# A change to a kernel

A Trainium2 kernel in raw Bass. Each change is traced through the code before it is run; then its result is given, and at the end why.

## The inputs

The reference program's inputs, by name, type and shape:

~~~text
L0_attn_x: float32 [4, 1024, 128]
L0_attn_qkv_w: float32 [128, 16, 192]
L0_attn_qkv_b: float32 [16, 192]
L0_attn_out_w: float32 [16, 64, 128]
L0_attn_out_b: float32 [128]
L0_ffn_w_gate: int32 [384, 128]
L0_ffn_w_up: int32 [384, 128]
L0_ffn_w_down: int32 [128, 384]
L1_attn_ln_w: float32 [128]
L1_attn_ln_b: float32 [128]
L1_attn_w_slow: float32 [128, 3088]
L1_attn_w_out: float32 [1024, 128]
L1_ffn_Wg: float32 [128, 8]
L1_ffn_W1: float32 [8, 128, 256]
L1_ffn_b1: float32 [8, 256]
L1_ffn_W2: float32 [8, 256, 128]
L1_ffn_b2: float32 [8, 128]
~~~

## The kernel

This version passes the check below. Parts that the changes do not touch are left out, as marked.

~~~python
from contextlib import ExitStack
import concourse.bass as bass
from concourse import mybir
F32 = mybir.dt.float32
F32R = mybir.dt.float32r
BF16 = mybir.dt.bfloat16
I32 = mybir.dt.int32
ALU = mybir.AluOpType
ACT = mybir.ActivationFunctionType
AX = mybir.AxisListType
P = 128
E = 128
B, S = 4, 1024
ROWS = S // P
H, D = 16, 64
PAIRS = H // 2
HID = 384
NHID = HID // P
X, XH, NXB = 8, 256, 2
TOP = 2
QG = 2
GB = ROWS // QG
EPS = 1e-5
# ... lines 24 to 30 stand in the diff
def flips_before(qb):
    return qb if qb < GB else GB + 2 * (qb - GB)
def block_kernel(nc, x, qkv_w, qkv_b, out_w, out_b, w_gate, w_up, w_down, ln_w, ln_b, w_slow, w_out,
                 Wg, W1, b1, W2, b2, out):
    top = ExitStack()
    with top:
        def sem(name):
            return top.enter_context(nc.semaphore(name))
# ... lines 39 to 42 left out
        pair = [psum("pair0", [P, 1024]), psum("pair1", [P, 1024])]
# ... lines 44 to 48 left out
        columns = sbuf("columns", [P, COLUMNS])
        minus_half = sbuf("minus_half", [P, ROWS])
        eps = sbuf("eps", [P, ROWS])
        slow_sb = sbuf("slow_sb", [P, 3, H * D])
        beta_w = sbuf("beta_w", [P, H])
        wout_sb = sbuf("wout_sb", [P, PAIRS, E])
# ... lines 55 to 57 left out
        kept = pair, flip, accum, misc, x1, ident, columns, minus_half, eps
        late = slow_sb, beta_w, wout_sb, wg_sb, b2_sb, late_loaded
        layer0(nc, sem, sbuf, kept, x, qkv_w, qkv_b, out_w, out_b, w_gate, w_up, w_down, ln_w, ln_b,
               w_slow, w_out, Wg, b1, b2, late)
        layer1(nc, sem, sbuf, kept, W1, W2, late, out)
# ... lines 63 to 69 stand in the diff
            return sbuf(name, shape, dt, ctx)
        ident_bf = sb("ident_bf", [P, P], BF16)
        mask = sb("mask", [P, P], BF16)
        stage = sb("stage", [COLUMNS, P])
        outb_bc = sb("outb_bc", [P, E])
        bv_bc = sb("bv_bc", [P, H * D])
        outw_sb = sb("outw_sb", [P, PAIRS, E])
# ... lines 77 to 79 left out
        xn_all = sb("xn_all", [P, B, ROWS, E])
        xn = sb("xn", [P, ROWS, E])
        xnT = sb("xnT", [P, S])
# ... lines 83 to 93 stand in the diff
        recip = sb("recip", [P, 2 * GB])
        recip_x = sb("recip_x", [P, 2 * GB, D])
        recip_T = sb("recip_T", [P, 512])
        probs = sb("probs", [P, 2, 2, S])
        probs_T = sb("probs_T", [P, 2, ROWS, 512])
        att_T = sb("att_T", [P, PAIRS, S])
        act_gate = sb("act_gate", [P, S])
        hid_T = sb("hid_T", [P, NHID, S])
        raw = att_T[:, 0:2, :].rearrange("p a b -> p (a b)").bitcast(I32)[:, 0:3 * HID] \
# ... lines 103 to 109 stand in the diff
        x_loaded, pair_loaded, q_scaled = sem("x_loaded"), sem("pair_loaded"), sem("q_scaled")
        ident_made, mask_made, const_step = sem("ident_made"), sem("mask_made"), sem("const_step")
        ints_scaled, setup_flipped, setup_copied = sem("ints_scaled"), sem("setup_flipped"), sem("setup_copied")
        bq_scaled, dve_step = sem("bq_scaled"), sem("dve_step")
        var_ready, rstd_ready, pool_step = sem("var_ready"), sem("rstd_ready"), sem("pool_step")
# ... lines 115 to 121 stand in the diff
        flip0_kept, flip1_kept = sem("flip0_kept"), sem("flip1_kept")
        recip_step, recip_ready = sem("recip_step"), sem("recip_ready")
        recip_flipped, recipT_kept = sem("recip_flipped"), sem("recipT_kept")
        pv_ready, att_kept = sem("pv_ready"), sem("att_kept")
        gate_ready, up_ready, silu_ready, hid_kept = sem("gate_ready"), sem("up_ready"), sem("silu_ready"), sem("hid_kept")
# ... lines 127 to 133 stand in the diff
            half = 512 * (qb % 2) if qb < GB else 0
            return slice(half, half + P * (qb + 1))
        with nc.Block() as block:
            @block.sync
            def _(sp):
                with sp.Fori(0, B) as b:
                    sp.dma_start(x1[:, bass.ds(b, 1), :, :].rearrange("p a r e -> p (a r) e"), x_v[b]).then_inc(x_loaded, 16)
                for w, src in enumerate((w_gate, w_up)):
                    sp.dma_start(raw[:, w, :].rearrange("p (j e) -> p j e", j=NHID),
# ... lines 143 to 151 stand in the diff
                sp.dma_start(bv_bc[:].rearrange("p (h d) -> p h d", h=H),
                             qkv_b[:, 2 * D:3 * D].unsqueeze(0).broadcast_to([P, H, D])).then_inc(small_loaded, 16)
                with sp.Fori(0, B) as b:
# ... lines 155 to 162 stand in the diff
                pool.memset(ident[:], 0.0).then_inc(const_step, 1)
                pool.wait_ge(const_step, 1)
                pool.affine_select(out=ident[:], in_=ident[:], compare_op=ALU.not_equal, fill=1.0, base=0,
                                   pattern=[[-1, P]], channel_multiplier=1).then_inc(ident_made, 1)
                pool.memset(minus_half[:], -0.5).then_inc(const_step, 1)
                pool.memset(mask[:], 0.0).then_inc(const_step, 1)
                pool.wait_ge(const_step, 3)
                pool.affine_select(out=mask[:], in_=mask[:], compare_op=ALU.is_ge, fill=MASKED, base=0,
                                   pattern=[[-1, P]], channel_multiplier=1).then_inc(mask_made, 1)
                pool.wait_ge(ident_made, 1)
                pool.tensor_copy(ident_bf[:], ident[:]).then_inc(mask_made, 1)
                for b in range(B):
                    pool.wait_ge(var_ready, b + 1)
                    pool.tensor_tensor(rstd[:, b, :], mv[:, b, :, 1], eps[:], ALU.add).then_inc(pool_step, 1)
                    pool.wait_ge(pool_step, b + 1)
                    pool.tensor_tensor(rstd[:, b, :], rstd[:, b, :], minus_half[:], ALU.pow).then_inc(rstd_ready, 1)
                with pool.Fori(0, B) as b:
                    pool.wait_ge(xn_ready, b + 1)
                    pool.wait_ge(xn_flipped1, b + CREDIT)
                    pool.wait_ge(consts_made, 2)
# ... lines 183 to 191 stand in the diff
                                       x1[:, bass.ds(b, 1), :, :].rearrange("p a r e -> p (a r) e"),
                                       outb_bc[:].unsqueeze(1).broadcast_to([P, ROWS, E]), ALU.add).then_inc(xob_ready, 1)
            @block.scalar
            def _(act):
# ... lines 196 to 207 stand in the diff
                    act.activation(probs[:, h, qb % 2, 0:P * (qb + 1)], pair[h][:, columns_of(qb)], ACT.Exp,
                                   bias=neg_max[:, i:i + 1], accum_out=row_sum[:, i:i + 1]).then_inc(probs_ready, 1)
                def keep_flip(it, qb, h):
                    g, key0 = group(qb)
                    lo = 0 if g == 0 else GB
                    act.wait_ge(flipped1, it * FLIPS + flips_before(qb) + (h if g else 0) + 1)
                    at = P * (qb % GB)
                    act.activation(probs_T[:, h, key0 + lo:key0 + qb + 1, at:at + P],
                                   flip[1][:, 0:P * (qb + 1 - lo)].rearrange("p (k q) -> p k q", q=P),
                                   ACT.Copy).then_inc(flip1_kept, 1)
                def keep_recip(it, g):
                    act.wait_ge(recip_flipped, it * QG + g + 1 + CREDIT)
                    act.wait_ge(att_kept, it * QG + g + CREDIT)
                    act.activation(recip_T[:], misc[:], ACT.Copy).then_inc(recipT_kept, 1)
                def begin(it):
                    for qb in range(2):
                        for h in range(2):
                            softmax(it, qb, h)
                def unit(it, n, more):
                    for qb in range(2):
                        keep_flip(it, qb, 1)
# ... lines 229 to 251 stand in the diff
                act.wait_ge(ints_loaded, 48)
                act.dma_start(outw_sb[:], out_w.rearrange("(n h) d e -> (h d) n e", h=2)).then_inc(outw_loaded, 16)
                slow_v = w_slow.rearrange("e (h f) -> e h f", h=H)
                for c in range(3):
                    act.dma_start(slow_sb[:, c, :].rearrange("p (h d) -> p h d", h=H),
                                  slow_v[:, :, c * D:(c + 1) * D]).then_inc(late_loaded, 16)
                act.dma_start(beta_w[:].unsqueeze(2), slow_v[:, :, 3 * D:3 * D + 1],
                              allow_slow_non_contiguous=True).then_inc(late_loaded, 16)
                act.dma_start(wout_sb[:], w_out.rearrange("(n p) e -> p n e", p=P)).then_inc(late_loaded, 16)
                act.dma_start(wg_sb[:], Wg).then_inc(late_loaded, 16)
                act.dma_start(b2_sb[:], b2).then_inc(late_loaded, 16)
# ... lines 263 to 271 stand in the diff
                        act.activation(act_gate[:], pair[0][:], ACT.Silu).then_inc(silu_ready, 1)
                    begin(b * PAIRS)
                    with act.Fori(0, PAIRS - 1) as n:
                        unit(b * PAIRS + n, n, True)
                    unit(b * PAIRS + PAIRS - 1, PAIRS - 1, False)
            @block.vector
            def _(dve):
                dve.sem_inc(flip0_kept, CREDIT)
                dve.sem_inc(att_kept, CREDIT)
                dve.sem_inc(hid_kept, CREDIT)
                dve.sem_inc(x1_kept, CREDIT)
                dve.memset(zero[:], 0.0).then_inc(consts_made, 1)
                dve.memset(scale_row[:], SCALE).then_inc(consts_made, 1)
# ... lines 285 to 298 left out
                with dve.Fori(0, B) as b:
                    dve.wait_ge(rstd_ready, b + 1)
                    for r in range(ROWS):
                        last = dve.tensor_scalar(xn_all[:, bass.ds(b, 1), r, :].rearrange("p a e -> p (a e)"),
                                                 x1[:, bass.ds(b, 1), r, :].rearrange("p a e -> p (a e)"),
                                                 mv[:, bass.ds(b, 1), r, 0:1].rearrange("p a e -> p (a e)"),
                                                 rstd[:, bass.ds(b, 1), r:r + 1].rearrange("p a e -> p (a e)"),
                                                 ALU.subtract, ALU.mult)
                    last.then_inc(xn_ready, 1)
                dve.wait_ge(setup_flipped, 1)
                dve.tensor_copy(gate_T[:], pair[0][:, 0:HID]).then_inc(setup_copied, 1)
                dve.tensor_copy(up_T[:], pair[0][:, HID:2 * HID]).then_inc(setup_copied, 1)
                dve.tensor_copy(down_T[:], pair[1][:, 0:HID]).then_inc(setup_copied, 1)
                dve.tensor_copy(columns[:], pair[1][:, 512:512 + COLUMNS]).then_inc(setup_copied, 1)
                dve.wait_ge(setup_copied, 4)
# ... lines 314 to 326 stand in the diff
                    dve.tensor_reduce(out=neg_max[:, i:i + 1], in_=pair[h][:, columns_of(qb)], axis=AX.X,
                                      op=ALU.max, negate=True).then_inc(max_ready, 1)
                def keep_flip(it, qb, h):
                    g, key0 = group(qb)
                    hi = qb + 1 if g == 0 else GB
                    dve.wait_ge(flipped0, it * FLIPS + flips_before(qb) + (h if g else 0) + 1)
                    at = P * (qb % GB)
                    dve.tensor_copy(probs_T[:, h, key0:key0 + hi, at:at + P],
                                    flip[0][:, 0:P * hi].rearrange("p (k q) -> p k q", q=P)).then_inc(flip0_kept, 1)
                def invert(it, g):
                    dve.wait_ge(probs_ready, it * SCORES + 2 * GB * (g + 1) + CREDIT)
                    dve.wait_ge(recip_flipped, it * QG + g + CREDIT)
                    dve.reciprocal(recip[:], row_sum[:, 2 * GB * g:2 * GB * (g + 1)]).then_inc(recip_step, 1)
                    dve.wait_ge(recip_step, it * QG + g + 1)
                    dve.tensor_copy(recip_x[:], recip[:].unsqueeze(2).broadcast_to([P, 2 * GB, D])).then_inc(recip_ready, 1)
                def normalise(it, n, g):
                    dve.wait_ge(recipT_kept, it * QG + g + 1 + CREDIT)
                    dve.wait_ge(pv_ready, it * QG + g + 1)
                    dve.tensor_tensor(att_T[:, bass.ds(n, 1), 512 * g:512 * (g + 1)].rearrange("p a q -> p (a q)"),
                                      accum[:], recip_T[:], ALU.mult).then_inc(att_kept, 1)
                def first_maxima(it):
                    for qb in range(2):
                        for h in range(2):
                            maximum(it, qb, h)
                def keep_values(it, n, half):
                    if half == 0:
                        dve.wait_ge(low_weighed, it + CREDIT)
                    dve.wait_ge(v_made, 2 * it + half + 1 + CREDIT)
                    dve.tensor_tensor(v_sb[:, GB * half:GB * (half + 1), :],
                                      (flip[0], misc)[half][:].rearrange("p (r d) -> p r d", r=GB),
                                      bv_bc[:, bass.ds(n * 2 * D, 2 * D)].unsqueeze(1).broadcast_to([P, GB, 2 * D]),
                                      ALU.add).then_inc(v_kept, 1)
                def unit(it, n, more):
                    for qb in range(2):
                        keep_flip(it, qb, 0)
# ... lines 362 to 388 stand in the diff
                    if more:
                        keep_values(it + 1, n + 1, 1)
                def add_branches(b, f):
                    dve.wait_ge(xob_ready, b + 1)
                    dve.wait_ge(branch_ready, 2 * b + f + 1)
                    rows = x1[:, bass.ds(b, 1), GB * f:GB * (f + 1), :].rearrange("p a r e -> p (a r e)")
                    dve.tensor_tensor(rows, flip[f][:], rows, ALU.add).then_inc(x1_kept, 1)
                def batch(b, first):
                    dve.wait_ge(xn_flipped0, b + 1)
# ... lines 398 to 406 stand in the diff
                        dve.wait_ge(silu_ready, b * NHID + j + 1)
                        dve.wait_ge(up_ready, b * NHID + j + 1)
                        dve.tensor_tensor(hid_T[:, j, :], pair[1][:], act_gate[:], ALU.mult).then_inc(hid_kept, 1)
                        if j:
                            keep_values(b * PAIRS, 0, j - 1)
                    first_maxima(b * PAIRS)
                    with dve.Fori(0, PAIRS - 1) as n:
                        unit(b * PAIRS + n, n, True)
                    unit(b * PAIRS + PAIRS - 1, PAIRS - 1, False)
# ... lines 416 to 421 left out
            def _(pe):
                pe.sem_inc(v_made, CREDIT)
                pe.sem_inc(low_weighed, CREDIT)
                pe.sem_inc(xn_flipped1, CREDIT)
# ... lines 426 to 432 stand in the diff
                for j in range(NHID):
                    pe.transpose(pair[1][:, j * P:(j + 1) * P], raw_f[:, 2, j * P:(j + 1) * P], ident[:])
# ... lines 435 to 446 stand in the diff
                    if half:
                        pe.wait_ge(recipT_kept, it * QG + CREDIT)
                    for r in range(GB):
                        last = pe.matmul((flip[0], misc)[half][:, P * r:P * (r + 1)],
# ... lines 451 to 472 stand in the diff
                    todo = [(h, at0, 0, qb + 1)] if qb < GB else [(0, at0 + h, 0, GB), (1, at0 + h, GB, qb + 1)]
                    for f, before, lo, hi in todo:
                        pe.wait_ge((flip0_kept, flip1_kept)[f], before)
                        for k in range(lo, hi):
                            last = pe.transpose(flip[f][:, P * (k - lo):P * (k - lo + 1)],
                                                probs[:, h, qb % 2, P * k:P * (k + 1)], ident[:])
                        last.then_inc((flipped0, flipped1)[f], 1)
                def flip_recip(it, g):
# ... lines 481 to 483 left out
                    else:
                        pe.wait_ge(recipT_kept, it * QG + 1 + CREDIT)
                    for qb in range(GB):
# ... lines 487 to 489 left out
                def weigh(it, g, lo, hi):
                    keys, key0 = GB * (g + 1), group(g * GB)[1]
                    if lo == 0:
                        done = it * FLIPS + flips_before(GB * (g + 1)) + CREDIT
                        pe.wait_ge(flip0_kept, done)
                        pe.wait_ge(flip1_kept, done)
                        pe.wait_ge(att_kept, it * QG + g + CREDIT)
                    for k in range(lo, hi):
                        at = P * max(0, k - GB * g)
                        for h in range(2):
                            last = pe.matmul(accum[D * h:D * (h + 1), at:512], lhsT=v_sb[:, k, D * h:D * (h + 1)],
                                             rhs=probs_T[:, h, key0 + k, at:512], start=k == 0, stop=k == keys - 1)
                    if hi == keys:
                        last.then_inc(pv_ready, 1)
                    elif g:
# ... lines 505 to 543 stand in the diff
                        first_scores(it + 1)
                        project_values(it + 1, 0)
                    weigh(it, 1, GB, 2 * GB)
                    if more:
                        project_values(it + 1, 1)
                def sum_branches(b, lo, hi):
                    for r in range(lo, hi):
                        dst = flip[r // GB][:, P * (r % GB):P * (r % GB + 1)]
                        for n in range(PAIRS):
                            pe.matmul(dst, lhsT=att_T[:, n, P * r:P * (r + 1)], rhs=outw_sb[:, n, :], start=n == 0, stop=False)
                        for j in range(NHID):
                            last = pe.matmul(dst, lhsT=hid_T[:, j, P * r:P * (r + 1)], rhs=down_T[:, P * j:P * (j + 1)],
                                             start=False, stop=j == NHID - 1)
                        if r % GB == GB - 1:
                            last.then_inc(branch_ready, 1)
                def batch(b, first):
                    pe.wait_ge(xn_placed, b + 1)
                    if not first:
                        pe.wait_ge(probs_ready, b * PAIRS * SCORES + CREDIT)
                    for r in range(ROWS):
                        last = pe.transpose(pair[0][:, P * r:P * (r + 1)], xn[:, r, :], ident[:])
                        if r == GB - 1:
                            last.then_inc(xn_flipped0, 1)
                    last.then_inc(xn_flipped1, 1)
                    if not first:
                        pe.wait_ge(outw_loaded, 16)
                        pe.wait_ge(att_kept, b * PAIRS * QG + CREDIT)
                        sum_branches(b - 1, 0, GB)
# ... lines 572 to 589 stand in the diff
                                pe.wait_ge(hid_kept, b * NHID + j + CREDIT)
                            for half in range(2):
                                last = pe.matmul(pair[h][:, 512 * half:512 * (half + 1)], lhsT=w_T[:, P * j:P * (j + 1)],
                                                 rhs=xnT[:, 512 * half:512 * (half + 1)], start=True, stop=True)
                            last.then_inc((gate_ready, up_ready)[h], 1)
                        if j:
                            if j == 1:
                                pe.wait_ge(x1_kept, 2 * b + CREDIT)
                            project_values(b * PAIRS, j - 1)
                    pe.wait_ge(silu_ready, (b + 1) * NHID)
                    pe.wait_ge(hid_kept, (b + 1) * NHID + CREDIT)
                    first_scores(b * PAIRS)
                    with pe.Fori(0, PAIRS - 1) as n:
                        unit(b * PAIRS + n, True)
                    unit(b * PAIRS + PAIRS - 1, False)
# ... lines 605 to 607 left out
                pe.wait_ge(att_kept, B * PAIRS * QG + CREDIT)
                sum_branches(B - 1, 0, ROWS)
# ... lines 610 to 616 stand in the diff
    PRODS = 2 * B - 1
    SUMS = B - 1
# ... lines 619 to 622 left out
    with ctx:
        def sb(name, shape, dt=F32):
            return sbuf(name, shape, dt, ctx)
        w1_sb = sb("w1_sb", [P, X, XH])
        w2_sb = sb("w2_sb", [P, X, NXB, E])
# ... lines 628 to 644 left out
        score = sb("score", [P, B, X])
# ... lines 646 to 661 left out
        outs_T = sb("outs_T", [P, PAIRS, P])
        hid = sb("hid", [P, 2, NXB, B * P])
# ... lines 664 to 684 left out
        def rows_of(t):
            return x1[:, :, bass.ds(t, 1), :].rearrange("p s a e -> p s (a e)")
        def row_of(t, s):
            return x1[:, s, bass.ds(t, 1), :].rearrange("p a e -> p (a e)")
# ... lines 689 to 693 left out
        with nc.Block() as block:
            @block.sync
            def _(sp):
                sp.dma_start(w1_sb[:], W1.rearrange("x e h -> e x h")).then_inc(experts_loaded, 16)
                sp.dma_start(w2_sb[:], W2.rearrange("x (j p) e -> p x j e", p=P)).then_inc(experts_loaded, 16)
                with sp.Fori(0, ROWS) as t:
                    sp.wait_ge(fin_ready, t + 1)
                    sp.dma_start(out_v[t], rows_of(t)).then_inc(stored, 16)
                sp.wait_ge(stored, 16 * ROWS)
            @block.gpsimd
            def _(pool):
# ... lines 705 to 708 left out
                def deviation(t, mv, rstd, ready, step, done):
                    pool.wait_ge(ready, t + 1)
                    pool.tensor_tensor(rstd[:], mv[:, :, 1], eps[:, 0:B], ALU.add).then_inc(varn_step, 1)
# ... lines 712 to 717 left out
                def residual(t):
                    pool.wait_ge(nrm_ready, t + 1)
                    pool.wait_ge(earlier_made, 1)
                    pool.tensor_tensor(rows_of(t), nrm[:], rows_of(t), ALU.add).then_inc(resid_ready, 1)
# ... lines 722 to 731 left out
                def row2(t):
# ... lines 733 to 736 left out
                    pool.tensor_tensor(terms[0][:].rearrange("p s (h d) -> p (s h) d", h=H),
                                       vs[:, 0:B - 1, :].rearrange("p s (h d) -> p (s h) d", h=H),
                                       M_2[:].rearrange("p s h -> p (s h)").unsqueeze(2).broadcast_to([P, (B - 1) * H, D]),
                                       ALU.mult).then_inc(row2_ready, 1)
                def sums(t, r):
# ... lines 742 to 745 left out
                    rows = terms[r % 2]
                    for k in range(1, r + 1):
                        if k > 1:
                            pool.wait_ge(sum_step, STEPS * t + (r - 1) * (r - 2) // 2 + k - 1)
                        pool.tensor_tensor(rows[:, 0, :], rows[:, 0, :], rows[:, k, :], ALU.add
# ... lines 751 to 776 left out
            def _(act):
                def begin(t):
# ... lines 779 to 781 left out
                    act.activation(h_T[:], flip[1][:], ACT.Identity, bias=lnb_col, scale=lnw_col).then_inc(hT_kept, 1)
# ... lines 783 to 792 left out
                def exps(t, s, first):
                    for k in range(2):
# ... lines 795 to 797 left out
                        act.activation(e_buf[:, k, :], pair[(3 * s + k) % 2][:], ACT.Relu, scale=-1.0).then_inc(low_ready, 1)
                        act.wait_ge(low_ready, 2 * (B * t + s) + k + 1)
                        act.activation(e_buf[:, k, :], e_buf[:, k, :], ACT.Exp, scale=-1.0).then_inc(e_ready, 1)
                def keep_values(t, s, first):
# ... lines 802 to 805 left out
                    act.activation(vs[:, s, :] if s else v_next[:], pair[(3 * s + 2) % 2][:], ACT.Copy).then_inc(vs_kept, 1)
# ... lines 807 to 809 left out
                def relus(t, e, first):
                    for j in range(NXB):
                        act.wait_ge(hid_ready, X * NXB * t + NXB * e + j + 1)
                        if e >= 2 or not first:
                            act.wait_ge(y_ready, X * t + e - 1)
                        act.activation(hid[:, e % 2, j, :], flip[j][:], ACT.Relu,
                                       bias=b1_col[:, NXB * e + j:NXB * e + j + 1]).then_inc(hid_kept, 1)
                def keep_out(t, r):
                    for j in range(2):
                        act.wait_ge(out_flipped, HALVES * t + 2 * r + j + 1)
                        act.activation(outs_T[:, PAIRS // 2 * j:PAIRS // 2 * (j + 1), :].rearrange("p n q -> p (n q)"),
# ... lines 821 to 826 left out
                def tile(t, first, last):
                    for s in range(B):
# ... lines 829 to 836 left out
                        elif not first:
# ... lines 838 to 855 left out
            def _(dve):
# ... lines 857 to 875 left out
                def normalise(src, dst, mv, rstd, rstd_ready, done, t):
                    dve.wait_ge(rstd_ready, t + 1)
                    for s in range(B):
                        last = dve.tensor_scalar(dst[:, s, :], src(s), mv[:, s, 0:1], rstd[:, s:s + 1],
                                                 ALU.subtract, ALU.mult)
# ... lines 881 to 892 left out
                def logits(t):
# ... lines 894 to 898 left out
                    dve.tensor_tensor(gate[:], z, over(mx), ALU.subtract).then_inc(logit_ready, 1)
                    dve.wait_ge(beta_exp, t + 1)
                    link(dve.tensor_scalar(sig[:, 1, :], sig[:, 1, :], 1.0, None, ALU.add))
                    link(dve.reciprocal(sig[:, 1, :], sig[:, 1, :]))
                    link(dve.tensor_tensor(beta[:].rearrange("p s h -> p (s h)"), sig[:, 0, :], sig[:, 1, :], ALU.mult))
                def gates(t):
# ... lines 905 to 907 left out
                    link(dve.tensor_reduce(out=total, in_=gate[:], axis=AX.X, op=ALU.add))
# ... lines 909 to 916 left out
                    link(dve.tensor_tensor(above[:], above[:], equal[:], ALU.add))
                    link(dve.tensor_reduce(out=rank[:], in_=above[:], axis=AX.X, op=ALU.add))
                    link(dve.scalar_tensor_tensor(rank[:], rank[:], float(TOP), gate[:], ALU.is_lt, ALU.mult))
                    link(dve.tensor_reduce(out=top_sum, in_=rank[:], axis=AX.X, op=ALU.add))
                    link(dve.reciprocal(inv, top_sum))
                    dve.tensor_tensor(score[:], rank[:], over(inv), ALU.mult).then_inc(score_ready, 1)
                    dve.wait_ge(score_ready, t + 1)
                def keep(t, s, first):
                    for k, dst in enumerate((qs[:, s % 2, :], ks[:, s, :])):
# ... lines 926 to 928 left out
                        dve.scalar_tensor_tensor(dst, pair[(3 * s + k) % 2][:], 0.0, e_buf[:, k, :],
                                                 ALU.max, ALU.add).then_inc(qk_kept, 1)
                def invert(t, s):
                    base = 3 * (B * t + s)
                    dve.wait_ge(qk_kept, 2 * (B * t + s + 1))
                    dve.tensor_reduce(out=inv_qk[:, s, 0, :], in_=heads(qs[:, s % 2, :]), axis=AX.X, op=ALU.add)
                    dve.tensor_reduce(out=inv_qk[:, s, 1, :], in_=heads(ks[:, s, :]), axis=AX.X, op=ALU.add).then_inc(inv_step, 1)
                    dve.wait_ge(inv_step, base + 1)
                    dve.reciprocal(inv_qk[:, s, :, :], inv_qk[:, s, :, :]).then_inc(inv_step, 1)
                    dve.wait_ge(inv_step, base + 2)
                    dve.tensor_tensor(U[:, s, s, :], inv_qk[:, s, 1, :], beta[:, s, :], ALU.mult).then_inc(inv_step, 1)
                    dve.wait_ge(inv_step, base + 3)
                    dve.scalar_tensor_tensor(decay[:, s, :], inv_qk[:, s, 1, :], -1.0, U[:, s, s, :], ALU.mult, ALU.mult)
# ... lines 942 to 949 left out
                def sum_products(t, r):
# ... lines 951 to 955 left out
                    dve.tensor_reduce(out=qk[:, 0:r + 1, :], in_=src[:, r:2 * r + 1, :].rearrange("p s (h d) -> p s h d", h=H),
                                      axis=AX.X, op=ALU.add).then_inc(prod_used, 1)
# ... lines 958 to 1043 left out
            def _(pe):
# ... lines 1045 to 1067 left out
                def project(t, s, c, first):
                    n = 3 * s + c
                    if c == 2:
                        pe.wait_ge(qk_kept, 2 * (B * t + s) + 1)
                    elif c == 1 and (s or not first):
                        pe.wait_ge(vs_kept, B * t + s)
                    elif c == 0 and (s or not first):
                        pe.wait_ge(qk_kept, 2 * (B * t + s))
                    for half in range(2):
                        last = pe.matmul(pair[n % 2][:, 512 * half:512 * (half + 1)], lhsT=h_T[:, P * s:P * (s + 1)],
                                         rhs=slow_sb[:, c, 512 * half:512 * (half + 1)], start=True, stop=True)
                    last.then_inc(part_ready, 1)
                def hidden(t, e, first):
                    for j in range(NXB):
# ... lines 1082 to 1085 left out
                        else:
                            pe.wait_ge(hid_kept, X * NXB * t + NXB * (e - 1) + j + 1)
                        pe.matmul(flip[j][:], lhsT=w1_sb[:, e, P * j:P * (j + 1)], rhs=nrm_T[:], start=True,
                                  stop=True).then_inc(hid_ready, 1)
                def expert(t, e, first):
                    pe.wait_ge(hid_kept, X * NXB * t + NXB * (e + 1))
# ... lines 1092 to 1098 left out
                def flip_scores(t):
                    pe.wait_ge(score_ready, t + 1)
                    pe.wait_ge(hid_kept, NXB * (X * t + 3 * XS + 1))
# ... lines 1102 to 1104 left out
                def flip_out(t, r, now, slot):
# ... lines 1106 to 1109 left out
                    for j in range(2):
# ... lines 1111 to 1114 left out
                        else:
                            pe.wait_ge(hid_kept, X * NXB * now + NXB * min(XS * (slot + 1), X - 1) + j + 1)
                        for n in range(PAIRS // 2):
                            at = P * (PAIRS // 2 * j + n)
# ... lines 1119 to 1189 left out
~~~

## The check

Each version is built for the chip and then run in the instruction-level simulator with its race detector on. The run must end, and the outputs must be finite and agree with the reference within bounds. A version can fail by a data race, a semaphore race, a deadlock, NaN or inf, wrong values, a read of memory that it has not written, or a refusal by the build. The simulator fills memory that was never written with NaN and refuses most reads of bytes that still belong to an earlier tile.

## Change 1, to the kernel above

~~~diff
--- before.py
+++ after.py
@@ -24,7 +24,7 @@
 SCALE = D ** -0.5
 INT_SCALE = 1.0 / 127.0
 MASKED = -0.7 * 3.4028234663852886e38
-COLUMNS = 2 * H + X * NXB + 2
+COLUMNS = 2 * PAIRS + X * NXB + 2
 CREDIT = 1
 SCORES = 2 * ROWS
 FLIPS = GB + 2 * GB
@@ -63,7 +63,7 @@
 def layer0(nc, sem, sbuf, kept, x, qkv_w, qkv_b, out_w, out_b, w_gate, w_up, w_down, ln_w, ln_b, w_slow, w_out, Wg, b1, b2, late):
     pair, flip, accum, misc, x1, ident, columns, minus_half, eps = kept
     slow_sb, beta_w, wout_sb, wg_sb, b2_sb, late_loaded = late
-    bq8, bk = columns[:, 0:H], columns[:, H:2 * H]
+    bq8, bk = columns[:, 0:PAIRS], columns[:, PAIRS:2 * PAIRS]
     ctx = ExitStack()
     with ctx:
         def sb(name, shape, dt=F32):
@@ -83,11 +83,9 @@
         stats = sb("stats", [P, ROWS, 6])
         mv = sb("mv", [P, B, ROWS, 2])
         rstd = sb("rstd", [P, B, ROWS])
-        w_qk = sb("w_qk", [P, 2, 2, 2, D])
+        w_qk = sb("w_qk", [P, 2, 2, D])
         w_v = sb("w_v", [P, 2, D])
-        q_st = [sb(f"q_st{h}", [P, S], F32R) for h in range(2)]
-        k_hi = [sb(f"k_hi{h}", [P, S], F32R) for h in range(2)]
-        k_lo = [sb(f"k_lo{h}", [P, S], F32R) for h in range(2)]
+        q_sb, k_sb = sb("q_sb", [P, S]), sb("k_sb", [P, S])
         v_sb = sb("v_sb", [P, ROWS, 2 * D])
         neg_max = sb("neg_max", [P, SCORES])
         row_sum = sb("row_sum", [P, SCORES])
@@ -103,7 +101,7 @@
             .rearrange("p (w n) -> p w n", w=3)
         raw_f = hid_T[:, 0:2, :].rearrange("p a b -> p (a b)")[:, 0:3 * HID].rearrange("p (w n) -> p w n", w=3)
         zero = sb("zero", [P, E])
-        scale_row = sb("scale_row", [P, 4 * D])
+        scale_row = sb("scale_row", [P, 2 * D])
         consts_made = sem("consts_made")
         ints_loaded, small_loaded = sem("ints_loaded"), sem("small_loaded")
         stage_loaded, outw_loaded = sem("stage_loaded"), sem("outw_loaded")
@@ -115,7 +113,7 @@
         xn_ready, xob_ready, xn_placed = sem("xn_ready"), sem("xob_ready"), sem("xn_placed")
         xn_flipped0, xn_flipped1 = sem("xn_flipped0"), sem("xn_flipped1")
         xnT_dve, xnT_act = sem("xnT_dve"), sem("xnT_act")
-        proj_made, hi_kept, lo_kept = sem("proj_made"), sem("hi_kept"), sem("lo_kept")
+        proj_made, q_kept, k_kept = sem("proj_made"), sem("q_kept"), sem("k_kept")
         v_made, v_kept, low_weighed = sem("v_made"), sem("v_kept"), sem("low_weighed")
         scores_ready, max_ready, probs_ready = sem("scores_ready"), sem("max_ready"), sem("probs_ready")
         flipped0, flipped1 = sem("flipped0"), sem("flipped1")
@@ -127,7 +125,7 @@
         branch_ready, x1_kept = sem("branch_ready"), sem("x1_kept")
         x_v = x.rearrange("b (r p) e -> b p r e", p=P)
         qkv_v = qkv_w.rearrange("e (n h) (c d) -> n e c h d", h=2, c=3)
-        qkvb_v = qkv_b.rearrange("h (c d) -> c h d", c=3)
+        qkvb_v = qkv_b.rearrange("(n h) (c d) -> c n h d", h=2, c=3)
         def group(qb):
             return qb // GB, (GB if qb < GB else 0)
         def columns_of(qb):
@@ -143,9 +141,9 @@
                                  src.rearrange("(j p) e -> p j e", p=P)).then_inc(ints_loaded, 16)
                 sp.dma_start(raw[:, 2, :], w_down).then_inc(ints_loaded, 16)
                 for c in range(2):
-                    for copy in range(2):
-                        sp.dma_start(stage[c * H:(c + 1) * H, copy * D:(copy + 1) * D], qkvb_v[c]).then_inc(stage_loaded, 16)
-                sp.dma_start(stage[2 * H:2 * H + X * NXB, :], b1.rearrange("x (j p) -> (x j) p", p=P)).then_inc(stage_loaded, 16)
+                    sp.dma_start(stage[c * PAIRS:(c + 1) * PAIRS, :].rearrange("n (h d) -> n h d", h=2),
+                                 qkvb_v[c]).then_inc(stage_loaded, 16)
+                sp.dma_start(stage[2 * PAIRS:2 * PAIRS + X * NXB, :], b1.rearrange("x (j p) -> (x j) p", p=P)).then_inc(stage_loaded, 16)
                 sp.dma_start(stage[COLUMNS - 2:COLUMNS - 1, :], ln_w.unsqueeze(0)).then_inc(stage_loaded, 16)
                 sp.dma_start(stage[COLUMNS - 1:COLUMNS, :], ln_b.unsqueeze(0)).then_inc(stage_loaded, 16)
                 sp.dma_start(outb_bc[:], out_b.unsqueeze(0).broadcast_to([P, E])).then_inc(small_loaded, 16)
@@ -155,8 +153,7 @@
                     with sp.Fori(0, PAIRS) as n:
                         sp.wait_ge(v_made, 2 * (b * PAIRS + n) + CREDIT)
                         for c in range(2):
-                            for copy in range(2):
-                                sp.dma_start(w_qk[:, c, :, copy, :], qkv_v[n, :, c]).then_inc(pair_loaded, 16)
+                            sp.dma_start(w_qk[:, c, :, :], qkv_v[n, :, c]).then_inc(pair_loaded, 16)
                         sp.dma_start(w_v[:], qkv_v[n, :, 2]).then_inc(pair_loaded, 16)
             @block.gpsimd
             def _(pool):
@@ -183,9 +180,9 @@
                     pool.tensor_tensor(xn[:], xn_all[:, bass.ds(b, 1), :, :].rearrange("p a r e -> p (a r) e"),
                                        zero[:].unsqueeze(1).broadcast_to([P, ROWS, E]), ALU.add).then_inc(xn_placed, 1)
                     with pool.Fori(0, PAIRS) as n:
-                        pool.wait_ge(pair_loaded, 80 * (b * PAIRS + n + 1))
-                        pool.tensor_tensor(w_qk[:, 0, :, :, :].rearrange("p h c d -> p (h c d)"),
-                                           w_qk[:, 0, :, :, :].rearrange("p h c d -> p (h c d)"),
+                        pool.wait_ge(pair_loaded, 48 * (b * PAIRS + n + 1))
+                        pool.tensor_tensor(w_qk[:, 0, :, :].rearrange("p h d -> p (h d)"),
+                                           w_qk[:, 0, :, :].rearrange("p h d -> p (h d)"),
                                            scale_row[:], ALU.mult).then_inc(q_scaled, 1)
                     pool.wait_ge(small_loaded, 32)
                     pool.tensor_tensor(x1[:, bass.ds(b, 1), :, :].rearrange("p a r e -> p (a r) e"),
@@ -196,12 +193,10 @@
                 act.sem_inc(probs_ready, CREDIT)
                 act.sem_inc(flip1_kept, CREDIT)
                 act.sem_inc(recipT_kept, CREDIT)
-                def keep_part(it, n, h, c):
-                    act.wait_ge(proj_made, 4 * it + 2 * c + h + 1)
+                def keep_queries(it, n):
+                    act.wait_ge(proj_made, 2 * it + 1)
                     act.wait_ge(bq_scaled, 1)
-                    bias = (bq8, bk)[c]
-                    act.activation((q_st, k_hi)[c][h][:], pair[h][:], ACT.Identity, bias=bias[:, bass.ds(2 * n + h, 1)]
-                                   ).then_inc(hi_kept, 1)
+                    act.activation(q_sb[:], pair[0][:], ACT.Identity, bias=bq8[:, bass.ds(n, 1)]).then_inc(q_kept, 1)
                 def softmax(it, qb, h):
                     i = 2 * qb + h
                     act.wait_ge(max_ready, it * SCORES + i + 1)
@@ -229,23 +224,23 @@
                         for h in range(2):
                             softmax(it, qb + 2, h)
                     keep_flip(it, 2, 1)
-                    softmax(it, 4, 0)
+                    for h in range(2):
+                        softmax(it, 4, h)
                     keep_flip(it, 3, 1)
-                    softmax(it, 4, 1)
-                    softmax(it, 5, 0)
+                    for h in range(2):
+                        softmax(it, 5, h)
                     keep_recip(it, 0)
-                    keep_flip(it, 4, 0)
-                    softmax(it, 5, 1)
                     for qb in range(4, ROWS - 2):
                         for h in range(2):
-                            if (qb, h) != (4, 0):
-                                keep_flip(it, qb, h)
+                            keep_flip(it, qb, h)
+                        for h in range(2):
                             softmax(it, qb + 2, h)
-                    for qb in range(ROWS - 2, ROWS):
-                        for h in range(2):
-                            keep_flip(it, qb, h)
-                            if more:
-                                keep_part(it + 1, n + 1, h, qb - (ROWS - 2))
+                    for h in range(2):
+                        keep_flip(it, ROWS - 2, h)
+                    if more:
+                        keep_queries(it + 1, n + 1)
+                    for h in range(2):
+                        keep_flip(it, ROWS - 1, h)
                     keep_recip(it, 1)
                     if more:
                         begin(it + 1)
@@ -263,9 +258,7 @@
                 with act.Fori(0, B) as b:
                     act.wait_ge(xn_flipped1, b + 1 + CREDIT)
                     act.activation(xnT[:, 512:1024], pair[0][:, 512:1024], ACT.Copy).then_inc(xnT_act, 1)
-                    for c in range(2):
-                        for h in range(2):
-                            keep_part(b * PAIRS, 0, h, c)
+                    keep_queries(b * PAIRS, 0)
                     for j in range(NHID):
                         act.wait_ge(gate_ready, b * NHID + j + 1)
                         act.wait_ge(hid_kept, b * NHID + j + CREDIT)
@@ -314,13 +307,9 @@
                 dve.tensor_scalar(bq8, bq8, SCALE, None, ALU.mult).then_inc(bq_scaled, 1)
                 dve.wait_ge(bq_scaled, 1)
                 dve.wait_ge(small_loaded, 32)
-                def keep_rest(it, n, h, c):
-                    dve.wait_ge(hi_kept, 4 * it + 2 * c + h + 1)
-                    rows = slice(D, P) if c == 0 else slice(0, P)
-                    bias = (bq8, bk)[c]
-                    dve.scalar_tensor_tensor((q_st, k_lo)[c][h][rows, :], pair[h][rows, :], bias[rows, bass.ds(2 * n + h, 1)],
-                                             (q_st, k_hi)[c][h][rows, :].bitcast(F32), ALU.add, ALU.subtract
-                                             ).then_inc(lo_kept, 1)
+                def keep_keys(it, n):
+                    dve.wait_ge(proj_made, 2 * it + 2)
+                    dve.tensor_scalar(k_sb[:], pair[1][:], bk[:, bass.ds(n, 1)], None, ALU.add).then_inc(k_kept, 1)
                 def maximum(it, qb, h):
                     i = 2 * qb + h
                     dve.wait_ge(scores_ready, it * SCORES + i + 1)
@@ -362,27 +351,26 @@
                         for h in range(2):
                             maximum(it, qb + 2, h)
                     keep_flip(it, 2, 0)
-                    maximum(it, 4, 0)
+                    for h in range(2):
+                        maximum(it, 4, h)
                     keep_flip(it, 3, 0)
-                    maximum(it, 4, 1)
-                    invert(it, 0)
                     for h in range(2):
                         maximum(it, 5, h)
+                    invert(it, 0)
                     for qb in range(4, ROWS - 2):
                         for h in range(2):
                             keep_flip(it, qb, h)
+                        for h in range(2):
                             maximum(it, qb + 2, h)
                     for h in range(2):
                         keep_flip(it, ROWS - 2, h)
                     normalise(it, n, 0)
                     for h in range(2):
-                        if more:
-                            keep_rest(it + 1, n + 1, h, 0)
                         keep_flip(it, ROWS - 1, h)
+                    if more:
+                        keep_keys(it + 1, n + 1)
                     invert(it, 1)
                     if more:
-                        for h in range(2):
-                            keep_rest(it + 1, n + 1, h, 1)
                         first_maxima(it + 1)
                         keep_values(it + 1, n + 1, 0)
                     normalise(it, n, 1)
@@ -398,9 +386,7 @@
                     dve.tensor_copy(xnT[:, 0:512], pair[0][:, 0:512]).then_inc(xnT_dve, 1)
                     if not first:
                         add_branches(b - 1, 0)
-                    for c in range(2):
-                        for h in range(2):
-                            keep_rest(b * PAIRS, 0, h, c)
+                    keep_keys(b * PAIRS, 0)
                     if not first:
                         add_branches(b - 1, 1)
                     for j in range(NHID):
@@ -426,7 +412,7 @@
                 pe.sem_inc(recip_flipped, CREDIT)
                 pe.wait_ge(ident_made, 1)
                 pe.wait_ge(ints_scaled, 1)
-                pe.wait_ge(stage_loaded, 16 * 7)
+                pe.wait_ge(stage_loaded, 16 * 5)
                 for w in range(2):
                     for j in range(NHID):
                         pe.transpose(pair[0][:, w * HID + j * P:w * HID + (j + 1) * P], raw_f[:, w, j * P:(j + 1) * P], ident[:])
@@ -435,12 +421,10 @@
                 pe.transpose(pair[1][:, 512:512 + COLUMNS], stage[:], ident[0:COLUMNS, 0:COLUMNS]).then_inc(setup_flipped, 1)
                 pe.wait_ge(mask_made, 2)
                 pe.wait_ge(setup_copied, 4)
-                def project(it, h, c):
-                    if c:
-                        pe.wait_ge(lo_kept, 4 * it + h + 1)
+                def project(it, c):
                     for half in range(2):
-                        last = pe.matmul(pair[h][:, 512 * half:512 * (half + 1)],
-                                         lhsT=w_qk[:, c, h, :, :].rearrange("p c d -> p (c d)"),
+                        last = pe.matmul(pair[c][:, 512 * half:512 * (half + 1)],
+                                         lhsT=w_qk[:, c, :, :].rearrange("p h d -> p (h d)"),
                                          rhs=xnT[:, 512 * half:512 * (half + 1)], start=True, stop=True)
                     last.then_inc(proj_made, 1)
                 def project_values(it, half):
@@ -451,22 +435,22 @@
                                          lhsT=xnT[:, P * (GB * half + r):P * (GB * half + r + 1)],
                                          rhs=w_v[:].rearrange("p h d -> p (h d)"), start=True, stop=True)
                     last.then_inc(v_made, 1)
-                def score(it, qb, h):
+                def score(it, qb):
                     if qb < 2:
-                        pe.wait_ge(lo_kept, 4 * it + 2 + h + 1)
-                    elif qb < GB:
-                        pe.wait_ge(probs_ready, it * SCORES + 2 * (qb - 2) + h + 1 + CREDIT)
+                        pe.wait_ge(q_kept, it + 1)
+                        pe.wait_ge(k_kept, it + 1)
                     else:
-                        pe.wait_ge(probs_ready, it * SCORES + 2 * (qb - 1) + h + 1 + CREDIT)
+                        pe.wait_ge(probs_ready, it * SCORES + 2 * (qb - (2 if qb < GB else 1)) + 2 + CREDIT)
                     L = P * (qb + 1)
                     at = columns_of(qb).start
                     for lo in range(0, L, 512):
-                        w = max(2 * P, min(512, L - lo))
-                        for k, part in enumerate((k_hi, k_lo)):
-                            pe.matmul(pair[h][:, at + lo:at + lo + w], lhsT=q_st[h][:, P * qb:P * (qb + 1)],
-                                      rhs=part[h][:, lo:lo + w], start=k == 0, stop=k == 1 and lo + 512 < L)
-                    pe.matmul(pair[h][:, at + L - P:at + L], lhsT=ident_bf[:], rhs=mask[:], start=False, stop=True
-                              ).then_inc(scores_ready, 1)
+                        w = min(512, L - lo)
+                        for h in range(2):
+                            pe.matmul(pair[h][:, at + lo:at + lo + w], lhsT=q_sb[D * h:D * (h + 1), P * qb:P * (qb + 1)],
+                                      rhs=k_sb[D * h:D * (h + 1), lo:lo + w], start=True, stop=lo + 512 < L)
+                    for h in range(2):
+                        pe.matmul(pair[h][:, at + L - P:at + L], lhsT=ident_bf[:], rhs=mask[:], start=False, stop=True
+                                  ).then_inc(scores_ready, 1)
                 def flip_probs(it, qb, h):
                     pe.wait_ge(probs_ready, it * SCORES + 2 * qb + h + 1 + CREDIT)
                     at0 = it * FLIPS + flips_before(qb) + CREDIT
@@ -505,39 +489,36 @@
                         last.then_inc(low_weighed, 1)
                 def first_scores(it):
                     for qb in range(2):
-                        for h in range(2):
-                            score(it, qb, h)
+                        score(it, qb)
                 def unit(it, more):
                     pe.wait_ge(v_kept, 2 * it + 1)
                     for qb in range(2):
                         for h in range(2):
                             flip_probs(it, qb, h)
-                        for h in range(2):
-                            score(it, qb + 2, h)
+                        score(it, qb + 2)
                     for h in range(2):
                         flip_probs(it, 2, h)
+                    score(it, 4)
                     for h in range(2):
-                        score(it, 4, h)
                         flip_probs(it, 3, h)
-                    score(it, 5, 0)
                     weigh(it, 0, 0, GB)
-                    score(it, 5, 1)
+                    score(it, 5)
                     flip_recip(it, 0)
                     for qb in range(4, ROWS - 2):
                         for h in range(2):
                             flip_probs(it, qb, h)
-                            score(it, qb + 2, h)
+                        score(it, qb + 2)
+                    for h in range(2):
+                        flip_probs(it, ROWS - 2, h)
                     if more:
                         pe.wait_ge(q_scaled, it + 2)
-                    for h in range(2):
-                        flip_probs(it, ROWS - 2, h)
-                        if more:
-                            pe.wait_ge(probs_ready, it * SCORES + 2 * (ROWS - 1) + h + 1 + CREDIT)
-                            project(it + 1, h, 0)
-                    for h in range(2):
-                        flip_probs(it, ROWS - 1, h)
-                        if more:
-                            project(it + 1, h, 1)
+                        pe.wait_ge(probs_ready, it * SCORES + 2 * (ROWS - 1) + 1 + CREDIT)
+                        project(it + 1, 0)
+                    flip_probs(it, ROWS - 1, 0)
+                    if more:
+                        pe.wait_ge(probs_ready, it * SCORES + 2 * (ROWS - 1) + 2 + CREDIT)
+                        project(it + 1, 1)
+                    flip_probs(it, ROWS - 1, 1)
                     weigh(it, 1, 0, GB)
                     flip_recip(it, 1)
                     if more:
@@ -572,18 +553,14 @@
                     pe.wait_ge(xnT_dve, b + 1)
                     pe.wait_ge(xnT_act, b + 1)
                     pe.wait_ge(q_scaled, b * PAIRS + 1)
-                    for h in range(2):
-                        project(b * PAIRS, h, 0)
+                    project(b * PAIRS, 0)
+                    project(b * PAIRS, 1)
                     if not first:
-                        sum_branches(b - 1, GB, ROWS - 2)
-                    for h in range(2):
-                        project(b * PAIRS, h, 1)
-                        if not first:
-                            sum_branches(b - 1, ROWS - 2 + h, ROWS - 1 + h)
+                        sum_branches(b - 1, GB, ROWS)
                     for j in range(NHID):
                         for h, w_T in enumerate((gate_T, up_T)):
                             if j == 0:
-                                pe.wait_ge(lo_kept, 4 * PAIRS * b + 2 + h + 1)
+                                pe.wait_ge((q_kept, k_kept)[h], PAIRS * b + 1)
                             elif h == 0:
                                 pe.wait_ge(silu_ready, b * NHID + j)
                             else:
@@ -610,7 +587,7 @@
 def layer1(nc, sem, sbuf, kept, W1, W2, late, out):
     pair, flip, accum, misc, x1, ident, columns, minus_half, eps = kept
     slow_sb, beta_w, wout_sb, wg_sb, b2_sb, late_loaded = late
-    b1_col, lnw_col, lnb_col = columns[:, 2 * H:2 * H + X * NXB], columns[:, COLUMNS - 2:COLUMNS - 1], columns[:, COLUMNS - 1:COLUMNS]
+    b1_col, lnw_col, lnb_col = columns[:, 2 * PAIRS:2 * PAIRS + X * NXB], columns[:, COLUMNS - 2:COLUMNS - 1], columns[:, COLUMNS - 1:COLUMNS]
     HD = H * D
     PARTS = 3 * B
     XS = X // B
~~~

### Trace

1. Hunks in the diff's order.
- `COLUMNS` goes from 2*16+16+2 = 50 to 2*8+16+2 = 34; `bq8`, `bk` become 8 columns each.
- `w_qk` loses its copy axis; `q_st`, `k_hi`, `k_lo` (F32R, per head) become `q_sb`, `k_sb`, fp32 [128,1024], both heads stacked on partitions.
- `scale_row` is 128 wide. Semaphores `hi_kept`, `lo_kept` become `q_kept`, `k_kept`. `qkvb_v` is indexed c, n, h, d.
- SP: two bias loads instead of four; three pair loads instead of five. Pool: 80 becomes 48.
- ACT: `keep_part` becomes `keep_queries`; softmaxes and flips are reordered. DVE: `keep_rest` becomes `keep_keys`; order changes.
- PE: stage wait 16*5; `project(it, c)` writes `pair[c]`; `score` does both heads with K = 64; `unit` and `batch` are reordered.
- Layer 1: column slices follow `PAIRS`.

2. Columns and stage. Rows 0-7 and 8-15 hold q and k biases, 16-31 b1, 32 and 33 ln_w and ln_b: all 34 rows are written. The DMAs are 2+1+1+1 = 5, matching `pe.wait_ge(stage_loaded, 16 * 5)`. The transpose uses `ident[0:COLUMNS, 0:COLUMNS]`, and output columns 512:546 of `pair[1]` stay in its second bank. Column n holds h*64+d down the partitions. Layer 1 reads 16:32, 32 and 33. Every offset agrees.

3. Pair weights. Each pair adds 3*16 = 48; at it = 9 Pool waits 480, which is ten full pairs. Can SP overwrite `w_qk` while PE reads it? SP waits `v_made >= 2*it + 1`, meaning both `project_values` of it-1 finished. PE issues `project(it, 0)` and `project(it, 1)` before those, and the Trainium skill's TensorE page states that matmuls complete in program order. Both `w_qk` slices are therefore free. The multiply is [128,128] by `scale_row` [128,128].

4. Counts. `proj_made` rises by 2 per it; `q_kept` and `k_kept` by 1. Batch 0 does it = 0, then seven units with `more` do 1 to 7, so 8 each; batch 1's first gives 9. The gate wait `PAIRS * b + 1` is 9 at b = 1, and score's `it + 1` at it = 8 is 9. ACT waits 2*it+1 (queries), DVE 2*it+2 (keys). Each counter has a single incrementing engine.

5. Operands of the projection. lhsT is `w_qk[:, c, :, :]` as [128, 128], giving output partition h*64+d. `q_sb` gets `bq8[:, bass.ds(n, 1)]`, with `bq_scaled` awaited; `k_sb` gets `bk` as a [P,1] scalar, on DVE, which waited `setup_copied` 4. One PSUM input each and fp32 SBUF outputs are legal. All 128 partitions of both tiles are written before scores.

6. Is the K = 64 score matmul safe? Head 0 uses partitions 0-63 and head 1 uses 64-127 for both lhsT and rhs: row tiles at 0 and 64, which are legal starts. Two row tiles may run together, and the PSUM page warns that different row tiles writing one bank × quadrant collide. Head 0 writes only `pair[0]` and head 1 only `pair[1]`: separate banks. The mask matmul with K = 128 into `pair[0]` follows head 1's matmul and needs the whole array, including both row tiles' rows, so it is not a disjoint row tile that could run beside either. This is the riskiest access. Head 0 and head 1 stay in different banks for every `lo`, and this closes the collision.

7. Flags. qb = 0: L = 128, w = 128, start True, stop False, then the mask on columns 0:128 with start False adds and stops. qb = 3: at = 512, L = 512, one bank. qb = 4: chunk 0:512 has stop True, chunk 512:640 start True, stop False, then the mask at 512:640. qb = 7: chunk 512:1024, mask 896:1024. Start clears only the bank being begun, and no other open group lies in it. Reads stop at P*(qb+1), so the dropped 256-column minimum leaves nothing unread.

8. PSUM reuse by score. qb = 2 waits it*16+0+2+1: both softmaxes of qb 0 are past. qb = 3 waits for qb 1. qb = 4 takes 2*(4-1)+2: qb 3 done, and qb 2 before it on ACT. qb = 7 takes 2*6+2: qb 6 done. The maxima precede their softmaxes through `max_ready`. In a unit, qb = 0 and 1 of it+1 wait `q_kept` and `k_kept`, so `pair[0]` and `pair[1]` have been read; in a batch the waits on `silu_ready` and `hid_kept` before `first_scores` show it.

9. `project(it+1, 0)` overwrites `pair[0]` after it*16+14+1+1: softmax (7,0), the last reader. `project(it+1, 1)` waits one more, softmax (7,1). In a batch, `pair[0]` is awaited through `xnT_dve` and `xnT_act`, and `pair[1]` through `probs_ready, b*PAIRS*SCORES + CREDIT`, or `setup_copied` at b = 0. Both hold. Old `q_sb`/`k_sb` readers precede these projections on PE, so `keep_queries` and `keep_keys` overwrite nothing live.

10. `probs` slot qb%2: softmax (qb+2) itself waits only for its maximum, and it is enough that both flips of qb precede `score(qb+2)` on PE. The order is flips 0, score 2; flips 1, score 3; flips 2, score 4; flips 3, score 5; flips 4, score 6; flips 5, score 7; flips 6 and 7, then `first_scores(it+1)`. Every pair closes.

11. Deadlock in the first half of a unit. PE `weigh(it, 0, 0, GB)` needs flips of qb 3 kept: DVE `keep_flip(3,0)` comes before its `maximum(5, ...)`, ACT `keep_flip(3,1)` before softmax 5. PE then runs score 5, DVE takes maxima 5 and `invert(0)`, whose `probs_ready` bound is softmax 3. `flip_recip(0)` follows score 5, then ACT `keep_recip(0)` after softmax 5. Some lines of `flip_recip` are left out; no order from them is assumed beyond the printed waits. For qb = 4: PE flip (4,1) waits flip (4,0) kept, which both ACT and DVE do next. Score 6 waits softmax 5, already passed.

12. Second half. Flip (6,1) needs (6,0) kept: ACT gets there after softmax 7, DVE after maximum 7, both served by score 7 already issued. `project(it+1, 0)` needs softmax (7,0) only. ACT `keep_queries` then waits for it, and PE's flip (7,0) needs only (6,1), kept earlier. DVE stops at `normalise(0)`: it needs `pv_ready` from `weigh(0)` and `keep_recip(0)`, both earlier. PE project 1, then flip (7,1) needs (7,0) kept by both; ACT has passed `keep_queries`. DVE `keep_keys` comes after flips 7, then `invert(1)`, which `flip_recip(1)` follows. `first_scores(it+1)` finds both kept counts at it+2. No cycle.

13. Batch. DVE does `add_branches(b-1, 0)`, fed by `sum_branches(b-1, 0, GB)` before the projections, then `keep_keys`, then `add_branches(b-1, 1)`, fed by the PE sums after both projections. Gate j = 0 waits `q_kept` and up waits `k_kept`, neither behind the gate itself. `branch_ready` still gets two increments per batch. `hid_T` is rewritten only after later PE matmuls signal.

14. `row_sum` for the next it is written after `first_maxima`, behind `invert(1)` on DVE. `probs_T` keys 4-7 are rewritten by flips that PE issues after `weigh(0)`. Numerically, plain fp32 q and k replace the split, with the same scale and bias, so values should not worsen.

15. No fault was found. The riskiest new access is the pair of K = 64 matmuls on different row tiles; it closes because `pair[h]` gives each its own banks. Residual doubt lies in the builder's handling of fp32 row tiles and in the omitted lines. The forecast is that the version passes.

Verdict before the run: it passes the check (chance of passing: 91 in 100).

### Result

The version passed the check. It also gave the right result on a Trainium2 chip.

## Why change 1 passed

A near version deadlocked:

~~~text
DeadlockException: Deadlock detected!
simulate(): machine quiescent with 32 timeline(s) still parked — deadlock:
  core 0 I-1512: parked on SemWait { wait: SyncWait { sync_type: semaphore, id: 104, ant_name: Some("stage_loaded"), wait_mode: sem_ge_imm, wait_value: Some(112), wait_reg: None }, receive_overhead_ns: 29 }
  core 0 I-180: parked on SemWait { wait: SyncWait { sync_type: semaphore, id: 107, ant_name: Some("pair_loaded"), wait_mode: sem_ge_reg, wait_value: None, wait_reg: Some("Pool_tmp_177") }, receive_overhead_ns: 35 }
[cut]
~~~

From that version to this one:

~~~diff
--- before.py
+++ after.py
@@ -413,5 +413,5 @@
                 pe.wait_ge(ident_made, 1)
                 pe.wait_ge(ints_scaled, 1)
-                pe.wait_ge(stage_loaded, 16 * 7)
+                pe.wait_ge(stage_loaded, 16 * 5)
                 for w in range(2):
                     for j in range(NHID):
~~~

The change halves the bias loads. Its place easiest to break is the constant on PE that counts them. SP now loads `stage` with one DMA for each `c` in `range(2)`, one for `b1`, one each for `ln_w` and `ln_b`: five increments of 16, so `stage_loaded` ends at 80. `pe.wait_ge(stage_loaded, 16 * 5)` asks for exactly 80, so PE transposes `stage` only after all 34 rows have landed. By the Trainium skill's DMA page, only the full increment means that a DMA's data has landed.

The near version differs in that one line alone, `16 * 7`. Its message names the wait, `stage_loaded` with `wait_value: Some(112)`. Nothing else in the printed code increments that semaphore, so 112 is never reached. The old code reached it with 4+3 = 7 loads.

The Pool wait on `pair_loaded` is likely a consequence: PE's opening `pe.sem_inc(v_made, CREDIT)` admits the first pair's loads, SP's next pair waits for `v_made` 3, and PE never gets to `project_values`. The message gives no value for that wait, so the pair is not named.

The rule, that a `wait_ge` is met only if the increments reach its value, comes from the code and the message.

The trace in hindsight. The forecast was right. Step 2 decided it: 2+1+1+1 = 5 DMAs against `16 * 5`, recounted as 80.

Step 3 has a wrong index: the projections that precede the `project_values` of it-1 are `project(it-1, 0)` and `project(it-1, 1)`, while `project(it, 0)` and `project(it, 1)` come later, in the unit of it-1 or, for the first it of a batch, in `batch`. The conclusion stands, since those of it-1 are the old readers of `w_qk`.

Step 12 is false where it says `project(it+1, 0)` "needs softmax (7,0) only": `pe.wait_ge(q_scaled, it + 2)` stands before it. It is also false that flip (7,0) "needs only (6,1)": `flip_probs` waits `probs_ready` at it*SCORES + 14 + 1 + CREDIT too. Neither closes a cycle: Pool's scaling needs only loads that SP issues once the values of it are made.

Steps 11 and 12 rest partly on the left-out lines of `flip_recip`. Step 6's remark on the K = 128 mask matmul is inference. The chip run settles the doubt about fp32 row tiles for this kernel.

To carry over. When a change removes or merges DMAs that increment one semaphore, recount the increments and compare the sum with every wait on that semaphore, including those on other engines.
